# First version of a raw Bass kernel for the conditional projection, top-4 router, shared FFN and sparsely dispatched expert FFN, with hand-written semaphores on all five engines

A Trainium2 kernel in raw Bass, reviewed for correctness before it was run.

## The reference

~~~python
import numpy as np
import jax
import jax.numpy as jnp
def _softmax(x, axis=-1):
    return jax.nn.softmax(x, axis=axis)
def _gelu(x):
    return jax.nn.gelu(x, approximate=True)
def _silu(x):
    return jax.nn.silu(x)
def _sigmoid(x):
    return jax.nn.sigmoid(x)
def _layernorm(x, axis=-1, eps=1e-05):
    m = jnp.mean(x, axis=axis, keepdims=True)
    v = jnp.var(x, axis=axis, keepdims=True)
    return (x - m) / jnp.sqrt(v + eps)
def _scatter_add(tgt, idx, src, axis=0):
    return tgt.at[idx].add(src)
def _segment_sum(src, seg, n):
    return jax.ops.segment_sum(src, seg, n)
kernel_name = 'mk_adaln_ffn_d1_seqx_r8_8c658a'
def setup_inputs(seed: int=0):
    np.random.seed(seed)
    _w = jnp.asarray
    def _rec_inputs():
        import jax
        import jax.numpy as jnp
        _rk = jax.random.key(seed)
        x = 7.22e-05 + 1 * jax.random.normal(jax.random.fold_in(_rk, 1), (8, 128, 512), jnp.float32)
        _lenS = 128 - jax.random.randint(jax.random.fold_in(_rk, 7), (8,), 0, max(1, 128 // 4) + 1, jnp.int32)
        _lenS2 = 128 - jax.random.randint(jax.random.fold_in(_rk, 8), (8,), 0, max(1, 128 // 4) + 1, jnp.int32)
        condB_coeff = 0.00219231 + 0.0100837 * jax.random.normal(jax.random.fold_in(_rk, 11), (8,), jnp.float32)
        _validS = jnp.arange(128)[None, :] < _lenS[:, None]
        _validS2 = jnp.arange(128)[None, :] < _lenS2[:, None]
        _causal = jnp.tril(jnp.ones((128, 128), dtype=bool))
        mask_Bx4096x4096_ik1 = jnp.where(jnp.ones((8, 512, 512), dtype=bool), 1, 0).astype(jnp.int32)
        return (x, condB_coeff, mask_Bx4096x4096_ik1)
    x, condB_coeff, mask_Bx4096x4096_ik1 = _rec_inputs()
    def _L0_cond_setup():
        import jax, jax.numpy as jnp
        import numpy as np
        B, S, D_IN, D_OUT = (4, 64, 512, 512)
        key = jax.random.key(seed)
        k1, k2, k3, k4, k5 = jax.random.split(key, 5)
        hidden_states = jax.random.normal(k1, (B, S, D_IN), dtype=jnp.float32)
        W = jax.random.normal(k2, (D_OUT, D_IN), dtype=jnp.float32) * 0.02
        b = jax.random.normal(k3, (D_OUT,), dtype=jnp.float32) * 0.02
        coeff = jax.random.normal(k4, (B,), dtype=jnp.float32) * 0.01
        mask = jax.random.randint(k5, (B, D_IN, D_OUT), 0, 2, dtype=jnp.int32)
        return {'hidden_states': hidden_states, 'W': W, 'b': b, 'coeff': coeff, 'mask': mask}
    _L0_cond_all = _L0_cond_setup()
    _L0_cond_in = {k: v for k, v in _L0_cond_all.items() if k in ('W', 'b')}
    del _L0_cond_all
    def _L0_ffn_setup():
        import jax, jax.numpy as jnp
        import numpy as np
        H = 512
        I = 256
        E = 16
        TOPK = 4
        SI = 256
        key = jax.random.key(seed)
        ks = jax.random.split(key, 9)
        s = 0.02
        return {'hidden_states': jax.random.normal(ks[0], (2, 256, H), dtype=jnp.float32), 'gate_w': jax.random.normal(ks[1], (E, H), dtype=jnp.float32) * s, 'bias': jnp.zeros((E,), dtype=jnp.float32), 'Wg': jax.random.normal(ks[2], (E, I, H), dtype=jnp.float32) * s, 'Wu': jax.random.normal(ks[3], (E, I, H), dtype=jnp.float32) * s, 'Wd': jax.random.normal(ks[4], (E, H, I), dtype=jnp.float32) * s, 'Sg': jax.random.normal(ks[5], (SI, H), dtype=jnp.float32) * s, 'Su': jax.random.normal(ks[6], (SI, H), dtype=jnp.float32) * s, 'Sd': jax.random.normal(ks[7], (H, SI), dtype=jnp.float32) * s}
    _L0_ffn_all = _L0_ffn_setup()
    _L0_ffn_in = {k: v for k, v in _L0_ffn_all.items() if k in ('gate_w', 'bias', 'Wg', 'Wu', 'Wd', 'Sg', 'Su', 'Sd')}
    del _L0_ffn_all
    return {'x': x, 'condB_coeff': condB_coeff, 'mask_Bx4096x4096_ik1': mask_Bx4096x4096_ik1, 'L0_cond_W': _L0_cond_in['W'], 'L0_cond_b': _L0_cond_in['b'], 'L0_ffn_gate_w': _L0_ffn_in['gate_w'], 'L0_ffn_bias': _L0_ffn_in['bias'], 'L0_ffn_Wg': _L0_ffn_in['Wg'], 'L0_ffn_Wu': _L0_ffn_in['Wu'], 'L0_ffn_Wd': _L0_ffn_in['Wd'], 'L0_ffn_Sg': _L0_ffn_in['Sg'], 'L0_ffn_Su': _L0_ffn_in['Su'], 'L0_ffn_Sd': _L0_ffn_in['Sd']}
def reference(x, condB_coeff, mask_Bx4096x4096_ik1, L0_cond_W, L0_cond_b, L0_ffn_gate_w, L0_ffn_bias, L0_ffn_Wg, L0_ffn_Wu, L0_ffn_Wd, L0_ffn_Sg, L0_ffn_Su, L0_ffn_Sd):
    import jax
    import jax.numpy as jnp
    def _L0_cond_ref(hidden_states, W, b, coeff, mask):
        import jax, jax.numpy as jnp
        import numpy as np
        B, S, D_IN, D_OUT = (4, 64, 512, 512)
        output = jnp.einsum('bsi,oi->bso', hidden_states, W) + b
        sign = (2 * mask - 1).astype(hidden_states.dtype)
        diff = jnp.einsum('bsi,bio->bso', hidden_states, sign)
        return output + diff * coeff[:, None, None]
    def _L0_ffn_ref(hidden_states, gate_w, bias, Wg, Wu, Wd, Sg, Su, Sd):
        import jax, jax.numpy as jnp
        import numpy as np
        H = 512
        I = 256
        E = 16
        TOPK = 4
        SI = 256
        orig_shape = hidden_states.shape
        x = hidden_states.reshape(-1, orig_shape[-1])
        scores = jax.nn.sigmoid(x @ gate_w.T) + bias
        topk_w, topk_idx = jax.lax.top_k(scores, TOPK)
        topk_w = topk_w / (jnp.sum(topk_w, axis=-1, keepdims=True) + 1e-20)
        cw = jnp.sum(jax.nn.one_hot(topk_idx, E, dtype=x.dtype) * topk_w[..., None], axis=1)
        g = jnp.einsum('th,eih->eti', x, Wg)
        u = jnp.einsum('th,eih->eti', x, Wu)
        z = jax.nn.silu(g) * u
        zw = z * cw.T[:, :, None]
        out = jnp.einsum('eti,ehi->th', zw, Wd)
        out = out + jax.nn.silu(x @ Sg.T) * (x @ Su.T) @ Sd.T
        return out.reshape(orig_shape)
    x = x + _L0_ffn_ref(_L0_cond_ref(x, L0_cond_W, L0_cond_b, condB_coeff, mask_Bx4096x4096_ik1), L0_ffn_gate_w, L0_ffn_bias, L0_ffn_Wg, L0_ffn_Wu, L0_ffn_Wd, L0_ffn_Sg, L0_ffn_Su, L0_ffn_Sd)
    return x
_drawn_inputs = setup_inputs
def setup_inputs(seed=0):
    import zlib
    import numpy as np
    out = dict(_drawn_inputs(seed))
    spreads = {'L0_ffn_bias': (0.0, 0.8)}
    factors = {'condB_coeff': 6.352,
     'L0_cond_W': 4.691,
     'L0_cond_b': 8.0,
     'L0_ffn_gate_w': 8.0,
     'L0_ffn_Wg': 8.0,
     'L0_ffn_Wu': 8.0,
     'L0_ffn_Wd': 8.0,
     'L0_ffn_Sg': 4.187,
     'L0_ffn_Su': 4.095,
     'L0_ffn_Sd': 4.143}
    for name, (base, spread) in spreads.items():
        noise = np.random.default_rng([zlib.crc32(name.encode()), seed]).standard_normal(out[name].shape)
        drawn = base * np.exp(spread * noise) if base else spread * noise
        out[name] = jnp.asarray(drawn.astype(out[name].dtype))
    for name, factor in factors.items():
        out[name] = (out[name] * factor).astype(out[name].dtype)
    return out
~~~

## The kernel

A first version; none has passed the check yet.

The kernel computes the conditioned projection, the sigmoid top-4 gate and the shared FFN over eight 128-token tiles. It then runs the experts only on the tokens routed to them, packed into 32 to 47 slots of 128 rows. Slot lists are built on chip with one-hot matmuls, rows are gathered from DRAM and weighted results are scatter-added into the residual sum. Every large product uses a float32r high and low split to stay close to fp32. The software pipeline is meant to run from the shared tiles straight into the expert slots, with runtime branches for the slot count and the weight changes.

~~~python
from contextlib import ExitStack
import concourse.bass as bass
from concourse import mybir
F32 = mybir.dt.float32
F32R = mybir.dt.float32r
BF16 = mybir.dt.bfloat16
I32 = mybir.dt.int32
U32 = mybir.dt.uint32
ALU = mybir.AluOpType
ACT = mybir.ActivationFunctionType
AX_X = mybir.AxisListType.X
P = 128
LOG_P = 7
TOPK = 4
WORD_BITS = 24
MARK = 64
def const_layout(E, n_slots):
    return {
        "ident": P, "before": P, "ones": P, "column": P, "slot": n_slots, "power": n_slots,
        "expert": E, "upto": E * E, "below": E * E, "run": E + 2, "token1": 1, "trash": 1,
    }
def adaln_ffn(nc, xT, x, coeff, mask, WT, bias_cond, gateT, bias_gate, WguT, WdT, SguT, SdT, consts, out):
    n_tiles = xT.shape[0]
    H = x.shape[2]
    KH = H // P
    E = gateT.shape[2]
    KI = WdT.shape[2]
    I = KI * P
    NT = n_tiles * P
    ROW = H + E
    MIN_SLOTS = TOPK * n_tiles
    MAX_SLOTS = MIN_SLOTS + E - 1
    NS = 2 * WORD_BITS
    assert MAX_SLOTS <= NS
    SH = n_tiles
    with ExitStack() as ctx:
        def sb(name, shape, dt=F32):
            return ctx.enter_context(nc.sbuf_tensor(name, shape, dt))
        def bank(name):
            return ctx.enter_context(nc.psum_tensor(name, [P, 512], F32))
        def sem(name):
            return ctx.enter_context(nc.semaphore(name))
        h_rows = nc.dram_tensor("h_rows", [NT, ROW], F32, kind="Internal").ap()
        sums = nc.dram_tensor("sums", [NT + P, H], F32, kind="Internal").ap()
        raw_gu = [sb(f"raw_gu{i}", [P, KH, 2 * I]) for i in range(2)]
        raw_d = [sb(f"raw_d{i}", [P, KI, H]) for i in range(2)]
        gu_hi = sb("gu_hi", [P, 2, KH, 2 * I], F32R)
        gu_lo = sb("gu_lo", [P, 2, KH, 2 * I], F32R)
        d_hi = sb("d_hi", [P, 2, KI, H], F32R)
        d_lo = sb("d_lo", [P, 2, KI, H], F32R)
        raw_mask = sb("raw_mask", [P, 2, KH * H], I32)
        sign = [sb(f"sign{i}", [P, KH, H], F32R) for i in range(2)]
        raw_xT = [sb(f"raw_xT{i}", [P, KH, P]) for i in range(2)]
        xT_hi = [sb(f"xT_hi{i}", [P, KH, P], F32R) for i in range(2)]
        xT_lo = [sb(f"xT_lo{i}", [P, KH, P], F32R) for i in range(2)]
        h_nat = [sb(f"h_nat{i}", [P, H]) for i in range(2)]
        hT_hi = sb("hT_hi", [P, n_tiles, KH, P], F32R)
        hT_lo = sb("hT_lo", [P, n_tiles, KH, P], F32R)
        b_cond = sb("b_cond", [P, H])
        c_col = sb("c_col", [P, n_tiles])
        x_nat = [t[:].rearrange("p k n -> p (k n)") for t in raw_xT]
        xg = [sb(f"xg{i}", [P, ROW]) for i in range(2)]
        silu = [sb(f"silu{i}", [P, I]) for i in range(2)]
        zT_hi = [sb(f"zT_hi{i}", [P, KI, P], F32R) for i in range(2)]
        zT_lo = [sb(f"zT_lo{i}", [P, KI, P], F32R) for i in range(2)]
        y = h_nat
        layout = const_layout(E, NS)
        k_all = sb("k_all", [P, sum(layout.values())])
        const, at = {}, 0
        for name, width in layout.items():
            const[name] = k_all[:, at:at + width]
            at += width
        before_r = sb("before_r", [P, P], F32R)
        ones_r = sb("ones_r", [P, P], F32R)
        column_b = sb("column_b", [P, P], BF16)
        slot_b = sb("slot_b", [P, NS, E], BF16)
        raw_gate = sb("raw_gate", [P, KH, E])
        gate_hi = sb("gate_hi", [P, KH, E], F32R)
        gate_lo = sb("gate_lo", [P, KH, E], F32R)
        b_gate = sb("b_gate", [P, E])
        scores = sb("scores", [P, n_tiles, E])
        top8 = sb("top8", [P, n_tiles, 8])
        idx8 = sb("idx8", [P, n_tiles, 8], U32)
        idxf = sb("idxf", [P, n_tiles, 8])
        wsum = sb("wsum", [P, n_tiles])
        winv = sb("winv", [P, n_tiles])
        wk = sb("wk", [P, n_tiles, TOPK])
        cw = sb("cw", [P, n_tiles, E])
        sel = sb("sel", [P, n_tiles, E], F32R)
        sel_all = sb("sel_all", [P, E], F32R)
        pos_i = sb("pos_i", [P, n_tiles * E], I32)
        sl_i = sb("sl_i", [P, n_tiles * E], I32)
        col_f = sb("col_f", [P, n_tiles, E])
        sl_f = sb("sl_f", [P, n_tiles, E])
        sl_b = sb("sl_b", [P, n_tiles, E], BF16)
        nt_i = sb("nt_i", [P, E], I32)
        nt_f = sb("nt_f", [P, E])
        end_f = sb("end_f", [P, E])
        base_f = sb("base_f", [P, E])
        active = sb("active", [P, E])
        active_e = sb("active_e", [P, E])
        rank = sb("rank", [P, E])
        last_run = sb("last_run", [P, 1])
        run_f = sb("run_f", [P, NS])
        run_i = sb("run_i", [1, NS], I32)
        run_odd = sb("run_odd", [1, NS], I32)
        first = sb("first", [P, NS])
        first_i = sb("first_i", [1, NS], I32)
        flags = sb("flags", [P, 2, NS])
        runs_f = sb("runs_f", [P, E + 2])
        runs_i = sb("runs_i", [1, E + 2], I32)
        words_f = sb("words_f", [P, 8])
        words = sb("words", [1, 8], I32)
        hot_e = sb("hot_e", [P, NS, E], BF16)
        AV = sb("AV", [P, n_tiles, 2, NS, E], BF16)
        found = sb("found", [P, NS])
        pad = sb("pad", [P, NS])
        take_i = sb("take_i", [P, NS], U32)
        give_i = sb("give_i", [P, NS], U32)
        cw_row = sb("cw_row", [P, E])
        cw_col = sb("cw_col", [P, MAX_SLOTS])
        scratch = raw_mask[:].rearrange("p a b -> p (a b)")
        B = [scratch[:, i * NT // 2:(i + 1) * NT // 2].bitcast(BF16).rearrange("p (t c) -> p t c", t=n_tiles)
             for i in range(2)]
        def part(start, *shape):
            n = 1
            for d in shape:
                n *= d
            v = scratch[:, start:start + n].bitcast(F32)
            if len(shape) == 2:
                return v.rearrange("p (a b) -> p a b", a=shape[0])
            return v.rearrange("p (a b c) -> p a b c", a=shape[0], b=shape[1])
        hot = part(0, n_tiles, E, TOPK)
        hotw = part(n_tiles * E * TOPK, n_tiles, E, TOPK)
        ended = part(0, NS, E)
        ended_a = part(NS * E, NS, E)
        begun = part(2 * NS * E, NS, E)
        tri = part(3 * NS * E, E, E)
        at_run = part(3 * NS * E, E + 2, E)
        ps_a = [bank(f"ps_a{i}") for i in range(2)]
        ps_b = [bank(f"ps_b{i}") for i in range(2)]
        ps_t = [bank(f"ps_t{i}") for i in range(2)]
        ps_z = bank("ps_z")
        ps_g = bank("ps_g")
        (s_small, s_wst0, s_wst1, s_whi, s_wlo, s_xhi, s_xlo, s_sign, s_cond, s_h, s_hT, s_hThi, s_hTlo,
         s_gate, s_gwhi, s_gwlo, s_sig, s_cw, s_cwst, s_sel, s_pos, s_words, s_dve, s_B, s_list, s_idx,
         s_up, s_silu, s_zmul, s_zT, s_zhi, s_zlo, s_down, s_ysh, s_yex, s_trash,
         s_guhi, s_gulo, s_dhi, s_dlo, s_xgT, s_xghi, s_xglo, s_cwsel, s_scat, s_done, s_out, s_const) = [
            sem(n) for n in (
                "small wst0 wst1 whi wlo xhi xlo sign cond h hT hThi hTlo gate gwhi gwlo sig cw cwst sel pos "
                "words dve B list idx up silu zmul zT zhi zlo down ysh yex trash guhi gulo dhi dlo xgT xghi xglo "
                "cwsel scat done out const").split()]
        s_xT = [sem(f"xT{i}") for i in range(2)]
        s_hst = [sem(f"hst{i}") for i in range(2)]
        s_mask = [sem(f"mask{i}") for i in range(2)]
        s_xnat = [sem(f"xnat{i}") for i in range(2)]
        s_yst = [sem(f"yst{i}") for i in range(2)]
        s_raw = [sem(f"raw{i}") for i in range(2)]
        s_gath = [sem(f"gath{i}") for i in range(2)]
        N_SMALL = 5
        lists_after = {m: range(4 * (m - 1), 4 * m) for m in range(1, 5)}
        def slots(eng, body):
            count = [None]
            def step(s):
                def more(then, otherwise):
                    if s + 1 < MIN_SLOTS:
                        then()
                        step(s + 1)
                    elif s + 1 == MAX_SLOTS:
                        otherwise()
                    else:
                        with eng.If(count[0] > s + 1):
                            then()
                            step(s + 1)
                        with eng.Else():
                            otherwise()
                body(s, more)
            eng.wait_ge(s_words, 1)
            count[0] = eng.value_load(words[0:1, 0:1], min_val=MIN_SLOTS, max_val=MAX_SLOTS)
            step(0)
        def flag_words(eng, kind):
            return [eng.value_load(words[0:1, 1 + 2 * kind + i:2 + 2 * kind + i], min_val=0, max_val=(1 << WORD_BITS) - 1)
                    for i in range(2)]
        def flag(pair, s):
            return (pair[s // WORD_BITS] >> (s % WORD_BITS)) & 1
        block = ctx.enter_context(nc.Block())
        @block.sync
        def _(sp):
            def tile_in(t):
                if t >= 2:
                    sp.wait_ge(s_xhi, t - 1)
                    sp.wait_ge(s_xlo, t - 1)
                    sp.wait_ge(s_sign, t - 1)
                sp.dma_start(raw_xT[t % 2][:], xT[t]).then_inc(s_xT[t % 2], 16)
                sp.dma_start(raw_mask[:, t % 2, :], mask[t].rearrange("p k n -> p (k n)")).then_inc(s_mask[t % 2], 16)
            sp.dma_start(raw_xT[0][:], xT[0]).then_inc(s_xT[0], 16)
            sp.dma_start(raw_gu[0][:], WT).then_inc(s_wst0, 16)
            sp.dma_start(raw_mask[:, 0, :], mask[0].rearrange("p k n -> p (k n)")).then_inc(s_mask[0], 16)
            for dst, src in ((b_cond[:], bias_cond), (c_col[:], coeff), (raw_gate[:], gateT), (b_gate[:], bias_gate),
                             (k_all[:], consts)):
                sp.dma_start(dst, src).then_inc(s_small, 16)
            tile_in(1)
            for t in range(n_tiles):
                if t + 2 < n_tiles:
                    tile_in(t + 2)
                if t == 3:
                    sp.dma_start(raw_gu[1][:], SguT).then_inc(s_wst1, 16)
                    sp.dma_start(raw_d[1][:], SdT).then_inc(s_wst1, 16)
                sp.wait_ge(s_h, 2 * (t + 1))
                sp.dma_start(h_rows[t * P:(t + 1) * P, 0:H], h_nat[t % 2][:]).then_inc(s_hst[t % 2], 16)
            sp.wait_ge(s_cw, 1)
            sp.dma_start(h_rows.rearrange("(t p) c -> p t c", p=P)[:, :, H:ROW], cw[:]).then_inc(s_cwst, 16)
            def run_in(e1, i):
                sp.dma_start(raw_gu[i][:], WguT[bass.ds(e1 - 1, 1), :, :, :].rearrange("e p k n -> (e p) k n")).then_inc(s_raw[i], 16)
                sp.dma_start(raw_d[i][:], WdT[bass.ds(e1 - 1, 1), :, :, :].rearrange("e p k n -> (e p) k n")).then_inc(s_raw[i], 16)
            sp.wait_ge(s_words, 1)
            sp.wait_ge(s_whi, 2)
            sp.wait_ge(s_wlo, 2)
            for r in range(2):
                run_in(sp.value_load(runs_i[0:1, r:r + 1], min_val=1, max_val=E), r)
            def slot(s, more):
                with sp.If(sp.value_load(first_i[0:1, s:s + 1], min_val=0, max_val=1) > 0):
                    run = sp.value_load(run_i[0:1, s:s + 1], min_val=0, max_val=E - 1)
                    e1 = sp.value_load(runs_i[0:1, bass.ds(run + 2, 1)], min_val=0, max_val=E)
                    with sp.If(e1 > 0):
                        for q in (s_guhi, s_gulo, s_dhi, s_dlo):
                            sp.wait_ge(q, s + 1)
                        known = sp.value_load(runs_i[0:1, bass.ds(run + 2, 1)], min_val=1, max_val=E)
                        with sp.If((run & 1) > 0):
                            run_in(known, 1)
                        with sp.Else():
                            run_in(known, 0)
                more(lambda: None, lambda: None)
            slots(sp, slot)
            sp.wait_ge(s_done, 1)
            sp.dma_start(out.rearrange("t p h -> (t p) h"), sums[0:NT, :]).then_inc(s_out, 16)
            sp.wait_ge(s_out, 16)
        def gather(pool, s):
            if s >= 2:
                pool.wait_ge(s_xgT, s - 1)
                pool.wait_ge(s_cwsel, s - 1)
            pool.indirect_dma_start(xg[s % 2][:], None, h_rows, bass.IndirectOffsetOnAxis(ap=take_i[:, s:s + 1], axis=0))\
                .then_inc(s_gath[s % 2], 16)
        @block.gpsimd
        def _(pool):
            def split_lo(s):
                pool.wait_ge((s_wst0, s_wst1)[s], 16 * (1 + s))
                pool.wait_ge(s_whi, s + 1)
                last = pool.tensor_tensor(gu_lo[:, s], raw_gu[s][:], gu_hi[:, s], ALU.subtract)
                if s:
                    last = pool.tensor_tensor(d_lo[:, s], raw_d[s][:], d_hi[:, s], ALU.subtract)
                last.then_inc(s_wlo, 1)
            split_lo(0)
            for t in range(n_tiles):
                pool.wait_ge(s_mask[t % 2], 16 * (t // 2 + 1))
                if t >= 2:
                    pool.wait_ge(s_cond, t - 1)
                pool.tensor_scalar(sign[t % 2][:], raw_mask[:, t % 2, :], 2, -1, ALU.mult, ALU.add).then_inc(s_sign, 1)
                if t == 5:
                    split_lo(1)
            pool.wait_ge(s_small, 16 * N_SMALL)
            pool.dma_start(sums[NT:NT + P, :], b_cond[:]).then_inc(s_trash, 16)
            def residual_in(m):
                pool.dma_start(x_nat[m % 2], x[m]).then_inc(s_xnat[m % 2], 16)
            pool.wait_ge(s_xhi, n_tiles)
            pool.wait_ge(s_xlo, n_tiles)
            residual_in(0)
            residual_in(1)
            for m in range(SH):
                pool.wait_ge(s_ysh, m + 1)
                pool.dma_start(sums[m * P:(m + 1) * P, :], y[m % 2][:]).then_inc(s_yst[m % 2], 16)
                if m + 2 < SH:
                    residual_in(m + 2)
                if m == SH - 3:
                    pool.wait_ge(s_idx, 1)
                    for q in s_hst:
                        pool.wait_ge(q, 16 * (n_tiles // 2))
                    pool.wait_ge(s_cwst, 16)
                    for s in range(2):
                        gather(pool, s)
            pool.wait_ge(s_trash, 16)
            for i in range(2):
                pool.wait_ge(s_yst[i], 16 * (SH // 2))
            def scatter(s):
                pool.wait_ge(s_yex, s + 1)
                if s:
                    pool.wait_ge(s_scat, 16 * s)
                pool.indirect_dma_start(sums, bass.IndirectOffsetOnAxis(ap=give_i[:, s:s + 1], axis=0), y[s % 2][:], None,
                                        compute_op=ALU.add).then_inc(s_scat, 16)
            def slot(s, more):
                if s >= 2:
                    scatter(s - 2)
                def otherwise():
                    if s:
                        scatter(s - 1)
                    scatter(s)
                    pool.wait_ge(s_scat, 16 * (s + 1))
                    pool.sem_inc(s_done, 1)
                def then():
                    if 2 <= s + 1 < MAX_SLOTS:
                        gather(pool, s + 1)
                more(then, otherwise)
            slots(pool, slot)
        def raw_run_here(eng, s, i):
            run = eng.value_load(run_i[0:1, s:s + 1], min_val=0, max_val=E - 1)
            eng.wait_ge(s_raw[i], (((run + 1) >> 1) + 1) * 32)
        def split_next(eng, word, s, gu, done, counted, before):
            with eng.If(flag(word, s) > 0):
                eng.wait_ge(*before)
                odd = eng.value_load(run_odd[0:1, s:s + 1], min_val=0, max_val=1)
                with eng.If(odd > 0):
                    raw_run_here(eng, s, 0)
                    gu(0).then_inc(done, 1)
                with eng.Else():
                    raw_run_here(eng, s, 1)
                    gu(1).then_inc(done, 1)
            with eng.Else():
                eng.wait_ge(*counted)
                eng.sem_inc(done, 1)
        @block.scalar
        def _(act):
            def split_hi(s):
                act.wait_ge((s_wst0, s_wst1)[s], 16 * (1 + s))
                last = act.copy(gu_hi[:, s], raw_gu[s][:])
                if s:
                    last = act.copy(d_hi[:, s], raw_d[s][:])
                last.then_inc(s_whi, 1)
            def x_hi(t):
                act.wait_ge(s_xT[t % 2], 16 * (t // 2 + 1))
                if t >= 2:
                    act.wait_ge(s_cond, t - 1)
                act.copy(xT_hi[t % 2][:], raw_xT[t % 2][:]).then_inc(s_xhi, 1)
            x_hi(0)
            split_hi(0)
            act.wait_ge(s_small, 16 * N_SMALL)
            act.copy(gate_hi[:], raw_gate[:]).then_inc(s_gwhi, 1)
            for t in range(n_tiles):
                if t + 1 < n_tiles:
                    x_hi(t + 1)
                act.wait_ge(s_hT, t + 1)
                act.copy(hT_hi[:, t], ps_t[t % 2][:]).then_inc(s_hThi, 1)
                if t == 4:
                    split_hi(1)
            act.wait_ge(s_gate, n_tiles)
            act.activation(scores[:], ps_g[:, 0:n_tiles * E], ACT.Sigmoid).then_inc(s_sig, 1)
            def silu_of(m):
                act.wait_ge(s_up, m + 1)
                if m >= 2:
                    act.wait_ge(s_zT, m - 1)
                act.activation(silu[m % 2][:], ps_a[m % 2][:, 0:I], ACT.Silu).then_inc(s_silu, 1)
            def zT_hi_of(m):
                act.wait_ge(s_zT, m + 1)
                if m >= 2:
                    act.wait_ge(s_down, m - 1)
                act.copy(zT_hi[m % 2][:], ps_z[:, 0:I]).then_inc(s_zhi, 1)
            for m in range(SH):
                silu_of(m)
                if m:
                    zT_hi_of(m - 1)
                if m == 5:
                    act.wait_ge(s_raw[0], 32)
                    act.copy(gu_hi[:, 0], raw_gu[0][:]).then_inc(s_guhi, 1)
                    act.copy(d_hi[:, 0], raw_d[0][:]).then_inc(s_dhi, 1)
            zT_hi_of(SH - 1)
            def row_hi(s):
                act.wait_ge(s_xgT, s + 1)
                act.wait_ge(s_up, SH + s - 1)
                act.copy(xT_hi[s % 2][:], ps_t[s % 2][:]).then_inc(s_xghi, 1)
            def weighted(s):
                act.wait_ge(s_down, SH + s + 1)
                act.wait_ge(s_cwsel, s + 1)
                if s < 2:
                    act.wait_ge(s_yst[s % 2], 16 * (SH // 2))
                else:
                    act.wait_ge(s_scat, 16 * (s - 1))
                act.activation(y[s % 2][:], ps_b[s % 2][:], ACT.Copy, scale=cw_col[:, s:s + 1]).then_inc(s_yex, 1)
            row_hi(0)
            act.wait_ge(s_words, 1)
            word = flag_words(act, 0)
            def slot(s, more):
                if s >= 2:
                    weighted(s - 2)
                if s:
                    split_next(act, word, s - 1, lambda i: act.copy(d_hi[:, i], raw_d[i][:]), s_dhi,
                               (s_silu, SH + s), (s_down, SH + s - 1))
                    zT_hi_of(SH + s - 1)
                def rest():
                    split_next(act, word, s, lambda i: act.copy(gu_hi[:, i], raw_gu[i][:]), s_guhi,
                               (s_silu, SH + s), (s_up, SH + s))
                    silu_of(SH + s)
                def then():
                    row_hi(s + 1)
                    rest()
                def otherwise():
                    silu_of(SH + s)
                    weighted(s - 1)
                    zT_hi_of(SH + s)
                    weighted(s)
                more(then, otherwise)
            slots(act, slot)
        @block.vector
        def _(dve):
            step = [0]
            def link(ins):
                step[0] += 1
                ins.then_inc(s_dve, 1)
            def linked():
                dve.wait_ge(s_dve, step[0])
            def chain(ins):
                link(ins)
                linked()
            dve.wait_ge(s_xT[0], 16)
            def x_lo(t):
                dve.wait_ge(s_xhi, t + 1)
                if t >= 2:
                    dve.wait_ge(s_cond, t - 1)
                dve.tensor_tensor(xT_lo[t % 2][:], raw_xT[t % 2][:], xT_hi[t % 2][:], ALU.subtract).then_inc(s_xlo, 1)
            x_lo(0)
            dve.wait_ge(s_gwhi, 1)
            dve.tensor_tensor(gate_lo[:], raw_gate[:], gate_hi[:], ALU.subtract).then_inc(s_gwlo, 1)
            link(dve.tensor_copy(before_r[:], const["before"]))
            link(dve.tensor_copy(ones_r[:], const["ones"]))
            link(dve.tensor_copy(column_b[:], const["column"]))
            link(dve.tensor_scalar(slot_b[:], const["slot"].unsqueeze(2).broadcast_to([P, NS, E]), float(MARK), None, ALU.add))
            for t in range(n_tiles):
                if t + 1 < n_tiles:
                    x_lo(t + 1)
                dve.wait_ge(s_cond, t + 1)
                dve.wait_ge(s_small, 16 * N_SMALL)
                if t >= 2:
                    dve.wait_ge(s_hT, t - 1)
                    dve.wait_ge(s_hst[t % 2], 16 * (t // 2))
                dve.scalar_tensor_tensor(h_nat[t % 2][:], ps_b[t % 2][:], c_col[:, t:t + 1], b_cond[:],
                                         ALU.mult, ALU.add).then_inc(s_h, 1)
                dve.wait_ge(s_h, 2 * t + 1)
                dve.tensor_tensor(h_nat[t % 2][:], h_nat[t % 2][:], ps_a[t % 2][:], ALU.add).then_inc(s_h, 1)
                dve.wait_ge(s_hThi, t + 1)
                dve.tensor_tensor(hT_lo[:, t], ps_t[t % 2][:], hT_hi[:, t], ALU.subtract).then_inc(s_hTlo, 1)
            dve.wait_ge(s_sig, 1)
            dve.wait_ge(s_sign, n_tiles)
            chain(dve.tensor_tensor(scores[:], scores[:], b_gate[:].unsqueeze(1).broadcast_to([P, n_tiles, E]), ALU.add))
            for t in range(n_tiles):
                link(dve.max(top8[:, t, :], scores[:, t, :]))
            linked()
            for t in range(n_tiles):
                link(dve.max_index(idx8[:, t, :], top8[:, t, :], scores[:, t, :]))
            link(dve.tensor_reduce(wsum[:], top8[:, :, 0:TOPK], AX_X, ALU.add))
            linked()
            link(dve.tensor_copy(idxf[:], idx8[:]))
            chain(dve.tensor_scalar(winv[:], wsum[:], 1e-20, None, ALU.add))
            for t in range(n_tiles):
                link(dve.tensor_tensor(hot[:, t], idxf[:, t, 0:TOPK].unsqueeze(1).broadcast_to([P, E, TOPK]),
                                       const["expert"].unsqueeze(2).broadcast_to([P, E, TOPK]), ALU.is_equal))
            link(dve.reciprocal(wsum[:], winv[:]))
            linked()
            with nc.allow_low_precision(reason="0 and 1"):
                dve.tensor_reduce(sel[:], hot, AX_X, ALU.add).then_inc(s_sel, 1)
            link(dve.tensor_tensor(wk[:], top8[:, :, 0:TOPK], wsum[:].unsqueeze(2).broadcast_to([P, n_tiles, TOPK]), ALU.mult))
            dve.wait_ge(s_sel, 1)
            with nc.allow_low_precision(reason="counts up to the number of tiles"):
                dve.tensor_reduce(sel_all[:], sel[:].bitcast(F32).rearrange("p t e -> p e t"), AX_X, ALU.add).then_inc(s_sel, 1)
            linked()
            for t in range(n_tiles):
                link(dve.tensor_tensor(hotw[:, t], hot[:, t], wk[:, t].unsqueeze(1).broadcast_to([P, E, TOPK]), ALU.mult))
            linked()
            dve.tensor_reduce(cw[:], hotw, AX_X, ALU.add).then_inc(s_cw, 1)
            dve.wait_ge(s_cw, 1)
            def zmul(m):
                dve.wait_ge(s_silu, m + 1)
                dve.tensor_tensor(silu[m % 2][:], silu[m % 2][:], ps_a[m % 2][:, I:2 * I], ALU.mult).then_inc(s_zmul, 1)
            def zT_lo_of(m):
                dve.wait_ge(s_zhi, m + 1)
                if m >= 2:
                    dve.wait_ge(s_down, m - 1)
                dve.tensor_tensor(zT_lo[m % 2][:], ps_z[:, 0:I], zT_hi[m % 2][:], ALU.subtract).then_inc(s_zlo, 1)
            def shared_out(m):
                dve.wait_ge(s_down, m + 1)
                dve.wait_ge(s_xnat[m % 2], 16 * (m // 2 + 1))
                dve.wait_ge(s_hst[m % 2], 16 * (n_tiles // 2))
                if m >= 2:
                    dve.wait_ge(s_yst[m % 2], 16 * (m // 2))
                dve.tensor_tensor(y[m % 2][:], x_nat[m % 2], ps_b[m % 2][:], ALU.add).then_inc(s_ysh, 1)
            def tables():
                dve.wait_ge(s_pos, 1)
                pos, counts = ps_g[:, 0:n_tiles * E], ps_g[:, n_tiles * E:n_tiles * E + E]
                link(dve.tensor_copy(pos_i[:], pos))
                chain(dve.tensor_scalar(nt_i[:], counts, float(P - 1), None, ALU.add))
                chain(dve.tensor_scalar(nt_i[:], nt_i[:], LOG_P, None, ALU.arith_shift_right))
                chain(dve.tensor_copy(nt_f[:], nt_i[:]))
                by_e = [P, E, E]
                upto = const["upto"].rearrange("p (a b) -> p a b", a=E)
                below = const["below"].rearrange("p (a b) -> p a b", a=E)
                chain(dve.tensor_tensor(tri, nt_f[:].unsqueeze(1).broadcast_to(by_e), upto, ALU.mult))
                link(dve.tensor_scalar(active[:], nt_f[:], 1.0, None, ALU.min))
                chain(dve.tensor_reduce(end_f[:], tri, AX_X, ALU.add))
                link(dve.tensor_tensor(base_f[:], end_f[:], nt_f[:], ALU.subtract))
                chain(dve.tensor_tensor(tri, active[:].unsqueeze(1).broadcast_to(by_e), below, ALU.mult))
                by_s = [P, NS, E]
                slot_of = const["slot"].unsqueeze(2).broadcast_to(by_s)
                link(dve.tensor_tensor(ended, slot_of, end_f[:].unsqueeze(1).broadcast_to(by_s), ALU.is_ge))
                chain(dve.tensor_reduce(rank[:], tri, AX_X, ALU.add))
                link(dve.tensor_tensor(ended_a, ended, active[:].unsqueeze(1).broadcast_to(by_s), ALU.mult))
                link(dve.tensor_tensor(active_e[:], active[:], const["expert"], ALU.mult))
                link(dve.tensor_tensor(begun, slot_of, base_f[:].unsqueeze(1).broadcast_to(by_s), ALU.is_ge))
                linked()
                by_r = [P, E + 2, E]
                link(dve.tensor_tensor(active_e[:], active_e[:], active[:], ALU.add))
                link(dve.tensor_reduce(run_f[:], ended_a, AX_X, ALU.add))
                link(dve.tensor_tensor(at_run, rank[:].unsqueeze(1).broadcast_to(by_r),
                                       const["run"].unsqueeze(2).broadcast_to(by_r), ALU.is_equal))
                link(dve.scalar_tensor_tensor(last_run[:], active[:, E - 1:E], -1.0, rank[:, E - 1:E], ALU.add, ALU.add))
                linked()
                link(dve.tensor_tensor(at_run, at_run, active_e[:].unsqueeze(1).broadcast_to(by_r), ALU.mult))
                link(dve.memset(first[:, 0:1], 1.0))
                link(dve.tensor_tensor(first[:, 1:NS], run_f[:, 1:NS], run_f[:, 0:NS - 1], ALU.not_equal))
                link(dve.tensor_copy(run_i[:], run_f[0:1, :]))
                linked()
                link(dve.tensor_reduce(runs_f[:], at_run, AX_X, ALU.add))
                link(dve.tensor_scalar(run_odd[:], run_i[:], 1, None, ALU.bitwise_and))
                link(dve.tensor_copy(first_i[:], first[0:1, :]))
                link(dve.tensor_scalar(flags[:, 0, :], run_f[:], last_run[:, 0:1], None, ALU.is_lt))
                linked()
                link(dve.tensor_copy(runs_i[:], runs_f[0:1, :]))
                link(dve.tensor_tensor(flags[:, 0, :], flags[:, 0, :], first[:], ALU.mult))
                link(dve.tensor_copy(flags[0:1, 1, :], run_odd[:]))
                linked()
                chain(dve.tensor_tensor(flags[0:1], flags[0:1], const["power"][0:1].unsqueeze(1).broadcast_to([1, 2, NS]), ALU.mult))
                link(dve.tensor_copy(words_f[0:1, 0:1], end_f[0:1, E - 1:E]))
                chain(dve.tensor_reduce(words_f[0:1, 1:5], flags[0:1].rearrange("p k (w b) -> p (k w) b", w=2), AX_X, ALU.add))
                dve.tensor_copy(words[0:1, 0:5], words_f[0:1, 0:5]).then_inc(s_words, 1)
            def places():
                link(dve.tensor_tensor(hot_e[:], begun, ended, ALU.subtract))
                chain(dve.tensor_scalar(sl_i[:], pos_i[:], LOG_P, None, ALU.arith_shift_right))
                link(dve.tensor_copy(sl_f[:], sl_i[:]))
                chain(dve.tensor_scalar(pos_i[:], pos_i[:], P - 1, None, ALU.bitwise_and))
                link(dve.tensor_copy(col_f[:], pos_i[:]))
                chain(dve.tensor_tensor(sl_f[:], sl_f[:], base_f[:].unsqueeze(1).broadcast_to([P, n_tiles, E]), ALU.add))
                chain(dve.scalar_tensor_tensor(sl_b[:], sel[:].bitcast(F32), float(MARK), sl_f[:], ALU.mult, ALU.add))
                for t in range(n_tiles):
                    link(dve.tensor_tensor(AV[:, t, 1], sl_b[:, t].unsqueeze(1).broadcast_to([P, NS, E]), slot_b[:], ALU.is_equal))
                linked()
                for t in range(n_tiles):
                    link(dve.tensor_scalar(AV[:, t, 0], AV[:, t, 1], const["token1"], None, ALU.mult))
                linked()
                for t in range(n_tiles):
                    link(dve.tensor_scalar(AV[:, t, 1], AV[:, t, 1], float(t), None, ALU.mult))
                linked()
            def columns(e):
                if e >= 2:
                    dve.wait_ge(s_list, e - 1)
                for t in range(n_tiles):
                    last = dve.tensor_scalar(B[e % 2][:, t, :], column_b[:], col_f[:, t, e:e + 1], None, ALU.is_equal)
                last.then_inc(s_B, 1)
            def indices():
                dve.wait_ge(s_list, E)
                chain(dve.tensor_copy(pad[:], ps_g[:, 0:NS]))
                chain(dve.scalar_tensor_tensor(found[:], ps_g[:, NS:2 * NS], float(P), pad[:], ALU.mult, ALU.add))
                link(dve.tensor_scalar(pad[:], found[:], 0.0, const["trash"], ALU.is_equal, ALU.mult))
                chain(dve.tensor_scalar(found[:], found[:], -1.0, None, ALU.add))
                link(dve.tensor_scalar(take_i[:], found[:], 0.0, None, ALU.max))
                link(dve.tensor_tensor(give_i[:], found[:], pad[:], ALU.add))
                linked()
                dve.memset(cw_row[:, 0:1], 0.0).then_inc(s_idx, 1)
            for m in range(SH):
                zmul(m)
                if m:
                    zT_lo_of(m - 1)
                    shared_out(m - 1)
                if m == 0:
                    tables()
                if m == 1:
                    places()
                if m in lists_after:
                    for e in lists_after[m]:
                        columns(e)
                if m == 4:
                    indices()
                if m == 5:
                    dve.wait_ge(s_guhi, 1)
                    dve.tensor_tensor(gu_lo[:, 0], raw_gu[0][:], gu_hi[:, 0], ALU.subtract).then_inc(s_gulo, 1)
                    dve.wait_ge(s_dhi, 1)
                    dve.tensor_tensor(d_lo[:, 0], raw_d[0][:], d_hi[:, 0], ALU.subtract).then_inc(s_dlo, 1)
            zT_lo_of(SH - 1)
            shared_out(SH - 1)
            def row_lo(s):
                dve.wait_ge(s_gath[s % 2], 16 * (s // 2 + 1))
                if s:
                    dve.wait_ge(s_cwsel, s)
                dve.tensor_tensor_reduce(cw_row[:], xg[s % 2][:, H:ROW], hot_e[:, s, :], 1.0, 0.0, ALU.mult, ALU.add,
                                         cw_col[:, s:s + 1]).then_inc(s_cwsel, 1)
                dve.wait_ge(s_xghi, s + 1)
                dve.wait_ge(s_up, SH + s - 1)
                dve.tensor_tensor(xT_lo[s % 2][:], ps_t[s % 2][:], xT_hi[s % 2][:], ALU.subtract).then_inc(s_xglo, 1)
            row_lo(0)
            word = flag_words(dve, 0)
            def less(i, lo, raw, hi, done, s):
                dve.wait_ge(done, s)
                return dve.tensor_tensor(lo[:, i], raw[i][:], hi[:, i], ALU.subtract)
            def slot(s, more):
                if s:
                    split_next(dve, word, s - 1, lambda i: less(i, d_lo, raw_d, d_hi, s_dhi, s + 1), s_dlo,
                               (s_zmul, SH + s), (s_down, SH + s - 1))
                    zT_lo_of(SH + s - 1)
                def then():
                    row_lo(s + 1)
                    split_next(dve, word, s, lambda i: less(i, gu_lo, raw_gu, gu_hi, s_guhi, s + 2), s_gulo,
                               (s_zmul, SH + s), (s_up, SH + s))
                    zmul(SH + s)
                def otherwise():
                    zmul(SH + s)
                    zT_lo_of(SH + s)
                more(then, otherwise)
            slots(dve, slot)
        @block.tensor
        def _(pe):
            def product(dst, pairs, which=None):
                n = len(pairs)
                for i in which or range(n):
                    lhs, rhs = pairs[i]
                    last = pe.matmul(dst, lhs, rhs, start=(i == 0), stop=(i == n - 1))
                return last
            def three(lhi, llo, rhi, rlo, chunks):
                hi = [(lhi[:, k], r(k)) for k in range(chunks) for r in (rhi, rlo)]
                return hi + [(llo[:, k], rhi(k)) for k in range(chunks)]
            def fixed(w, *at):
                return lambda k: w[(slice(None),) + at + (k,)]
            def cond(t):
                pe.wait_ge(s_xhi, t + 1)
                pe.wait_ge(s_xlo, t + 1)
                pe.wait_ge(s_whi, 1)
                pe.wait_ge(s_wlo, 1)
                if t >= 2:
                    pe.wait_ge(s_h, 2 * (t - 1))
                i = t % 2
                product(ps_a[i][:], three(xT_hi[i], xT_lo[i], fixed(gu_hi, 0), fixed(gu_lo, 0), KH))
                pe.wait_ge(s_sign, t + 1)
                product(ps_b[i][:], [(h[i][:, k], sign[i][:, k]) for h in (xT_hi, xT_lo) for k in range(KH)]).then_inc(s_cond, 1)
            def turn(t):
                pe.wait_ge(s_h, 2 * (t + 1))
                pe.wait_ge(s_small, 16 * N_SMALL)
                if t >= 2:
                    pe.wait_ge(s_hTlo, t - 1)
                for k in range(KH):
                    last = pe.transpose(ps_t[t % 2][:, k * P:(k + 1) * P], h_nat[t % 2][:, k * P:(k + 1) * P], const["ident"])
                last.then_inc(s_hT, 1)
            def gate(t):
                pe.wait_ge(s_hThi, t + 1)
                pe.wait_ge(s_hTlo, t + 1)
                pe.wait_ge(s_gwlo, 1)
                product(ps_g[:, t * E:(t + 1) * E], three(hT_hi[:, t], hT_lo[:, t], fixed(gate_hi), fixed(gate_lo), KH))\
                    .then_inc(s_gate, 1)
            for t in range(n_tiles + 2):
                if t < n_tiles:
                    cond(t)
                if 1 <= t <= n_tiles:
                    turn(t - 1)
                if t >= 2:
                    gate(t - 2)
            UP = 3 * KH
            THIRDS = [range(0, UP // 3), range(UP // 3, 2 * UP // 3), range(2 * UP // 3, UP)]
            def up_pairs(m, gh, gl):
                if m < SH:
                    return three(hT_hi[:, m], hT_lo[:, m], gh, gl, KH)
                i = m % 2
                return three(xT_hi[i], xT_lo[i], gh, gl, KH)
            def up(m, pairs, part):
                if part == 0 and m >= 2:
                    pe.wait_ge(s_zmul, m - 1)
                last = product(ps_a[m % 2][:], pairs, THIRDS[part])
                if part == 2:
                    last.then_inc(s_up, 1)
            def turn_z(m):
                pe.wait_ge(s_zmul, m + 1)
                if m:
                    pe.wait_ge(s_zlo, m)
                for k in range(KI):
                    last = pe.transpose(ps_z[:, k * P:(k + 1) * P], silu[m % 2][:, k * P:(k + 1) * P], const["ident"])
                last.then_inc(s_zT, 1)
            def down(m, dh, dl):
                pe.wait_ge(s_zhi, m + 1)
                pe.wait_ge(s_zlo, m + 1)
                if 2 <= m < SH + 2:
                    pe.wait_ge(s_ysh, m - 1)
                elif m >= SH + 2:
                    pe.wait_ge(s_yex, m - SH - 1)
                product(ps_b[m % 2][:], three(zT_hi[m % 2], zT_lo[m % 2], dh, dl, KI)).then_inc(s_down, 1)
            def positions():
                pe.wait_ge(s_sel, 2)
                pe.wait_ge(s_sig, 1)
                pe.wait_ge(s_dve, 2)
                flat = sel[:].rearrange("p t e -> p (t e)")
                for t in range(n_tiles - 1):
                    n = n_tiles - 1 - t
                    pe.matmul(ps_g[:, (t + 1) * E:n_tiles * E], ones_r[:], sel[:, t:t + 1, :].broadcast_to([P, n, E]),
                              start=(t == 0), stop=False, skip_group_check=True)
                pe.matmul(ps_g[:, 0:n_tiles * E], before_r[:], flat, start=False, stop=True, skip_group_check=True)
                pe.matmul(ps_g[:, n_tiles * E:n_tiles * E + E], ones_r[:], sel_all[:], start=True, stop=True,
                          skip_group_check=True).then_inc(s_pos, 1)
            def make_list(e):
                pe.wait_ge(s_B, e + 1)
                for t in range(n_tiles):
                    last = pe.matmul(ps_g[:, 0:2 * NS], B[e % 2][:, t, :], AV[:, t, :, :, e],
                                     start=(e == 0 and t == 0), stop=(e == E - 1 and t == n_tiles - 1))
                last.then_inc(s_list, 1)
            def turn_rows(s):
                pe.wait_ge(s_gath[s % 2], 16 * (s // 2 + 1))
                if s >= 2:
                    pe.wait_ge(s_xglo, s - 1)
                for k in range(KH):
                    last = pe.transpose(ps_t[s % 2][:, k * P:(k + 1) * P], xg[s % 2][:, k * P:(k + 1) * P], const["ident"])
                last.then_inc(s_xgT, 1)
            pe.wait_ge(s_h, 2 * n_tiles)
            pe.wait_ge(s_hTlo, n_tiles)
            pe.wait_ge(s_whi, 2)
            pe.wait_ge(s_wlo, 2)
            sh_gu = (fixed(gu_hi, 1), fixed(gu_lo, 1))
            sh_d = (fixed(d_hi, 1), fixed(d_lo, 1))
            for m in range(SH):
                pairs = up_pairs(m, *sh_gu)
                up(m, pairs, 0)
                if m:
                    turn_z(m - 1)
                up(m, pairs, 1)
                if m == SH - 1:
                    turn_rows(0)
                up(m, pairs, 2)
                if m:
                    down(m - 1, *sh_d)
                if m == 0:
                    positions()
                for e in lists_after.get(m, ()):
                    make_list(e)
            pe.wait_ge(s_words, 1)
            odd_words = flag_words(pe, 1)
            def run_weights(s):
                odd = flag(odd_words, s)
                g = pe.snap(odd * (KH * 2 * I), min_val=0, max_val=KH * 2 * I)
                d = pe.snap(odd * (KI * H), min_val=0, max_val=KI * H)
                def moving(w, base, n):
                    flat = w[:].rearrange("p w k n -> p (w k n)")
                    return lambda k: flat[:, bass.ds(base + k * n, n)]
                return ((moving(gu_hi, g, 2 * I), moving(gu_lo, g, 2 * I)), (moving(d_hi, d, H), moving(d_lo, d, H)))
            d_of = {-1: sh_d}
            def slot(s, more):
                gu_w, d_of[s] = run_weights(s)
                pe.wait_ge(s_guhi, s + 1)
                pe.wait_ge(s_gulo, s + 1)
                pe.wait_ge(s_xghi, s + 1)
                pe.wait_ge(s_xglo, s + 1)
                m = SH + s
                pairs = up_pairs(m, *gu_w)
                up(m, pairs, 0)
                turn_z(m - 1)
                up(m, pairs, 1)
                def last_part():
                    up(m, pairs, 2)
                    if s:
                        pe.wait_ge(s_dhi, s)
                        pe.wait_ge(s_dlo, s)
                    down(m - 1, *d_of[s - 1])
                def then():
                    turn_rows(s + 1)
                    last_part()
                def otherwise():
                    last_part()
                    turn_z(m)
                    pe.wait_ge(s_dhi, s + 1)
                    pe.wait_ge(s_dlo, s + 1)
                    down(m, *d_of[s])
                more(then, otherwise)
            slots(pe, slot)
def kernel(x, condB_coeff, mask_Bx4096x4096_ik1, L0_cond_W, L0_cond_b, L0_ffn_gate_w, L0_ffn_bias,
           L0_ffn_Wg, L0_ffn_Wu, L0_ffn_Wd, L0_ffn_Sg, L0_ffn_Su, L0_ffn_Sd):
    import numpy as np
    import concourse.bacc as bacc
    from concourse.bass_utils import run_bass_kernel_spmd
    def rows(a):
        a = np.asarray(a)
        a = a.reshape(*a.shape[:-2], a.shape[-2] // P, P, a.shape[-1])
        return np.ascontiguousarray(np.swapaxes(a, -3, -2))
    def turned(a):
        return rows(np.swapaxes(np.asarray(a), -1, -2))
    def spread(a):
        return np.ascontiguousarray(np.broadcast_to(np.asarray(a), (P, a.shape[0])))
    def constants(E, n_tokens):
        i, n = np.arange(P), 2 * WORD_BITS
        e = np.arange(E)
        row = {
            "ident": i[:, None] == i, "before": i[:, None] < i, "ones": np.ones((P, P)), "column": i,
            "slot": np.arange(n), "power": 2.0 ** (np.arange(n) % WORD_BITS), "expert": e,
            "upto": (e[None] <= e[:, None]).ravel(), "below": (e[None] < e[:, None]).ravel(),
            "run": np.arange(E + 2), "token1": i[:, None] + 1, "trash": n_tokens + 1 + i[:, None],
        }
        return np.concatenate([np.broadcast_to(row[k], (P, w)).astype(np.float32)
                               for k, w in const_layout(E, n).items()], axis=1)
    arrays = {
        "xT": turned(x),
        "x": np.ascontiguousarray(x),
        "coeff": spread(condB_coeff),
        "mask": rows(mask_Bx4096x4096_ik1),
        "WT": turned(L0_cond_W),
        "bias_cond": spread(L0_cond_b),
        "gateT": turned(L0_ffn_gate_w),
        "bias_gate": spread(L0_ffn_bias),
        "WguT": turned(np.concatenate([np.asarray(L0_ffn_Wg), np.asarray(L0_ffn_Wu)], axis=1)),
        "WdT": turned(L0_ffn_Wd),
        "SguT": turned(np.concatenate([np.asarray(L0_ffn_Sg), np.asarray(L0_ffn_Su)], axis=0)),
        "SdT": turned(L0_ffn_Sd),
        "consts": constants(L0_ffn_gate_w.shape[0], x.shape[0] * x.shape[1]),
    }
    nc = bacc.Bacc("TRN2", target_bir_lowering=False, num_devices=1)
    args = [nc.dram_tensor(n, a.shape, mybir.dt.from_np(a.dtype), kind="ExternalInput").ap() for n, a in arrays.items()]
    out = nc.dram_tensor("out", x.shape, F32, kind="ExternalOutput").ap()
    adaln_ffn(nc, *args, out)
    r = run_bass_kernel_spmd(nc, [arrays], core_ids=[0])
    return r.results[0]["out"]
~~~

## The check

The check is the build for the chip, then a run in the instruction-level simulator with its race detector on. The run must end, and the outputs must be finite and agree with the reference within bounds. The ways it can end:

A. it passes
B. a data race: two accesses to the same memory (SBUF, PSUM or DRAM) that nothing orders, a PSUM bank conflict among them
C. a semaphore race: a wait that different increments can meet, or an increment or clear that is not ordered with a wait and can change what the wait sees
D. deadlock or hang: instructions wait on each other for ever, whether the build finds the cycle, the simulator stops, or the run times out
E. NaN or inf turns up in an output or on the way
F. wrong values: finite, but they differ from the reference by more than the check allows
G. a read of memory that was never written or still holds another tile's data, or an access out of bounds
H. the build refuses the kernel: no space, an operand or instruction that the hardware rules do not allow, or a check of the builder such as low-precision accumulation
I. the chip stops the program with an error

## The review, before the run

**Least trusted place: the hand-over from the last shared tile (m = 7) to expert slot 0.** The waits, engine by engine:

- **PE.** The `for m in range(SH)` loop calls `turn_z(m - 1)` only for m = 1..7, so tiles 0..6 are turned and `s_zT` stands at 7. `turn_z(7)` and `down(7)` are issued inside `slot(0)`. That slot first executes `pe.wait_ge(s_xghi, s + 1)` and `pe.wait_ge(s_xglo, s + 1)`, both for value 1.
- **ACT.** The only producer of the first `s_xghi` is `row_hi(0)`. In program order it follows `zT_hi_of(SH - 1)`, which executes `act.wait_ge(s_zT, m + 1)`, that is 8. The eighth increment is `turn_z(7)`, behind PE's wait on `s_xghi`. This closes a cycle.
- **DVE.** The first `s_xglo` comes from `row_lo(0)`, after `zT_lo_of(SH - 1)` and `shared_out(SH - 1)`. Those need `s_zhi` at 8 and `s_down` at 8. `down(7)` is in `last_part()` of PE's slot 0. This is a second cycle, independent of the first.
- **Pool.** It also stops, at `pool.wait_ge(s_ysh, 8)`.

No data-dependent branch avoids this. `step(0)` runs `body(0, ...)` unconditionally, and no other call gives the first `s_xghi` or `s_xglo`. Later slots are ordered correctly: `then()` issues `row_hi(s + 1)` and `row_lo(s + 1)` before `silu_of(SH + s)` and the z split. Only the first transition has the reverse order.

**Earlier phases, which must run for the hang to appear first**

- Input tiles: `tile_in(t)` waits for `s_xhi`, `s_xlo` and `s_sign` at t-1, so both raw buffers are free. Each parity semaphore has one load in flight.
- `h_nat`: its rewrite waits for `s_hT >= t-1` and `s_hst >= 16*(t//2)`. The in-place add waits for `s_h >= 2t+1`. Safe.
- PSUM `ps_a`, `ps_b`, `ps_t` and `ps_z`: each reuse waits for the last reader (`s_h`, `s_zmul`, `s_ysh`, `s_hTlo`, `s_zlo`). ACT and DVE reads of a bank are chained through `s_hThi`, `s_silu` and `s_zhi`.
- `ps_g`: the gate groups are sequential, and `positions()` waits for `s_sig`. Its first start matmul clears the whole bank's bits, as the Trainium skill's "PSUM — Partial Sum Buffer" states. Columns 0:16 are therefore overwritten by the `before_r` matmul and the rest accumulate. The counts then start a new group without losing data.
- Scratch over `raw_mask`: `s_sign >= 8` precedes `hot`, `s_cw` precedes `ended`, and `hot_e` is chained before `B`. Ranges end at 2592 of 4096 words.
- `make_list` and `columns` alternate through `s_B` and `s_list`; no cycle at m = 1..4.
- `turn_rows(0)` at m = 7 needs `s_gath[0]`. Pool issues that gather after `s_ysh >= 6`, which PE's m = 6 makes reachable.
- Weights of run 0: `s_raw[0] >= 32` counts both loads. `gu_hi[:, 0]` is free because ACT has waited for `s_gate`.

**Smaller doubts**

- SBUF adds up to about 210.5 KB per partition. The usable space is about 208 KiB (about 212,800 bytes), so it fits narrowly.
- Many compute operands pair 2-D with 3-D shapes, such as `hT_hi[:, t]` with `ps_t[t % 2][:]`. Element counts agree, but a strict builder could refuse them.
- In `indices()`, `found` is read for `pad` and rewritten in place with no wait between. This is a write after read on one engine.
- Numerics: slot marks up to 111 and tokens up to 128 are exact in bf16. Flag words stay below 2^24. The three-product split is ample.

Chances: A 2%, B 5%, C 2%, D 78%, E 1%, F 2%, G 2%, H 7%, I 1%.

Forecast: D

## The result

The version deadlocked.

~~~text
DeadlockException: Deadlock detected!
simulate(): machine quiescent with 5 timeline(s) still parked — deadlock:
  core 0 I-11947: parked on SemWait { wait: SyncWait { sync_type: semaphore, id: 130, ant_name: Some("zhi"), wait_mode: sem_ge_imm, wait_value: Some(8), wait_reg: None }, receive_overhead_ns: 11 }
  core 0 I-19103: parked on SemWait { wait: SyncWait { sync_type: semaphore, id: 141, ant_name: Some("xghi"), wait_mode: sem_ge_imm, wait_value: Some(1), wait_reg: None }, receive_overhead_ns: 12 }
  core 0 I-290: parked on SemWait { wait: SyncWait { sync_type: semaphore, id: 136, ant_name: Some("guhi"), wait_mode: sem_ge_imm, wait_value: Some(2), wait_reg: None }, receive_overhead_ns: 0 }
  core 0 I-4246: parked on SemWait { wait: SyncWait { sync_type: semaphore, id: 133, ant_name: Some("ysh"), wait_mode: sem_ge_imm, wait_value: Some(8), wait_reg: None }, receive_overhead_ns: 8 }
  core 0 I-5055: parked on SemWait { wait: SyncWait { sync_type: semaphore, id: 129, ant_name: Some("zT"), wait_mode: sem_ge_imm, wait_value: Some(8), wait_reg: None }, receive_overhead_ns: 4 }
  Core 0: PE waits for ACT, ACT waits for PE.
  The program has branches, so an instruction said to be still to come may never run.
  Core 0: PE is stuck at I-19103 (EventSemaphore, just before kernel.py:620): xghi (Sem141) is 0 and must be >= 1. ACT I-5059 (TensorCopy, kernel.py:368) would add 1, but comes 3 instructions after I-5055, where ACT is stuck; 46 more instructions would add to it.
  Core 0: ACT is stuck at I-5055 (EventSemaphore, just before kernel.py:355): zT (Sem129) is 7 and must be >= 8. PE I-19129 (Matmult, kernel.py:677) would add 1, but comes 12 instructions after I-19103, where PE is stuck; 62 more instructions would add to it.
  Core 0: SP is stuck at I-290 (EventSemaphore, just before kernel.py:228): guhi (Sem136) is 1 and must be >= 2. ACT I-5126 (TensorCopy, kernel.py:388) would add 1, but comes 25 instructions after I-5055, where ACT is stuck; 137 more instructions would add to it.
  Core 0: PL is stuck at I-4246 (DMACopy, kernel.py:271): ysh (Sem133) is 7 and must be >= 8. DVE I-11953 (TensorTensor, kernel.py:482) would add 1, but comes 4 instructions after I-11947, where DVE is stuck.
  Core 0: DVE is stuck at I-11947 (EventSemaphore, just before kernel.py:475): zhi (Sem130) is 7 and must be >= 8. ACT I-5056 (TensorCopy, kernel.py:355) would add 1, but comes 1 instruction after I-5055, where ACT is stuck; 62 more instructions would add to it.
~~~

## The repair

A later version passed the same check. Against the failing version:

~~~diff
--- before.py
+++ after.py
@@ -361,7 +361,6 @@
                     act.wait_ge(s_raw[0], 32)
                     act.copy(gu_hi[:, 0], raw_gu[0][:]).then_inc(s_guhi, 1)
                     act.copy(d_hi[:, 0], raw_d[0][:]).then_inc(s_dhi, 1)
-            zT_hi_of(SH - 1)
             def row_hi(s):
                 act.wait_ge(s_xgT, s + 1)
                 act.wait_ge(s_up, SH + s - 1)
@@ -383,7 +382,7 @@
                 if s:
                     split_next(act, word, s - 1, lambda i: act.copy(d_hi[:, i], raw_d[i][:]), s_dhi,
                                (s_silu, SH + s), (s_down, SH + s - 1))
-                    zT_hi_of(SH + s - 1)
+                zT_hi_of(SH + s - 1)
                 def rest():
                     split_next(act, word, s, lambda i: act.copy(gu_hi[:, i], raw_gu[i][:]), s_guhi,
                                (s_silu, SH + s), (s_up, SH + s))
@@ -580,8 +579,6 @@
                     dve.tensor_tensor(gu_lo[:, 0], raw_gu[0][:], gu_hi[:, 0], ALU.subtract).then_inc(s_gulo, 1)
                     dve.wait_ge(s_dhi, 1)
                     dve.tensor_tensor(d_lo[:, 0], raw_d[0][:], d_hi[:, 0], ALU.subtract).then_inc(s_dlo, 1)
-            zT_lo_of(SH - 1)
-            shared_out(SH - 1)
             def row_lo(s):
                 dve.wait_ge(s_gath[s % 2], 16 * (s // 2 + 1))
                 if s:
@@ -600,12 +597,14 @@
                 if s:
                     split_next(dve, word, s - 1, lambda i: less(i, d_lo, raw_d, d_hi, s_dhi, s + 1), s_dlo,
                                (s_zmul, SH + s), (s_down, SH + s - 1))
-                    zT_lo_of(SH + s - 1)
+                zT_lo_of(SH + s - 1)
                 def then():
                     row_lo(s + 1)
                     split_next(dve, word, s, lambda i: less(i, gu_lo, raw_gu, gu_hi, s_guhi, s + 2), s_gulo,
                                (s_zmul, SH + s), (s_up, SH + s))
                     zmul(SH + s)
+                    if s == 0:
+                        shared_out(SH - 1)
                 def otherwise():
                     zmul(SH + s)
                     zT_lo_of(SH + s)
~~~

## Which parts matter

Each of these was run through the same check:

- only the part of the repair at lines 364 to 364 (from `zT_hi_of(SH - 1)`) of the failing version: deadlocked, as before
- only the part of the repair at lines 386 to 386 (from `zT_hi_of(SH + s - 1)`) of the failing version: deadlocked, as before
- only the part of the repair at lines 583 to 584 (from `zT_lo_of(SH - 1)`) of the failing version: deadlocked, as before
- only the part of the repair at lines 603 to 603 (from `zT_lo_of(SH + s - 1)`) of the failing version: deadlocked, as before
- only the part of the repair at lines 609 to 609 (from `def otherwise():`) of the failing version: deadlocked, as before
- the repair without its part at lines 364 to 364 (from `zT_hi_of(SH - 1)`) of the failing version: deadlocked, as before

## Why

The fault is an order reversal at the hand-over from the last shared tile (m = 7, since `SH` is 8) to expert slot 0. It is in the ACT and DVE programs, set against the PE program.

**PE order.** The shared loop calls `turn_z(m - 1)` and `down(m - 1, *sh_d)` under `if m:`, so for m = 1 to 7. That is seven of each, for tiles 0 to 6. `turn_rows(0)` runs at m = 7. Then `slot(0)` executes `pe.wait_ge(s_xghi, s + 1)` and `pe.wait_ge(s_xglo, s + 1)`. Only after both come `up(m, pairs, 0)`, `turn_z(m - 1)` (the eighth `s_zT`) and, in `last_part()`, the eighth `down`.

**ACT order.** `zT_hi_of(SH - 1)`, which opens with `act.wait_ge(s_zT, m + 1)` for value 8, stands before `row_hi(0)`, which gives the first `s_xghi`.

**Cycle 1.** PE is the waiter on `s_xghi`; its holder `row_hi(0)` is behind ACT's wait on `s_zT`. The eighth `s_zT` is behind PE's wait. The message says the same: `xghi (Sem141) is 0 and must be >= 1` and `zT (Sem129) is 7 and must be >= 8`.

**Cycle 2.** DVE runs `zT_lo_of(SH - 1)` and `shared_out(SH - 1)` before `row_lo(0)`, which gives the first `s_xglo`. `zT_lo_of(7)` needs `s_zhi` at 8, which ACT gives only after the eighth `s_zT`. `shared_out(7)` needs `s_down` at 8. PE produces both the eighth `s_zT` and the eighth `s_down` only after its wait on `s_xglo`.

**The other engines.** DVE is parked at `zhi (Sem130) is 7 and must be >= 8`. The tool names only the PE–ACT cycle, because PE stops one wait earlier. Pool waits for the eighth `s_ysh`, from `shared_out(7)`. SP waits for `s_guhi` at 2; its wait is `sp.wait_ge(q, s + 1)`, so it has reached slot 1. Both are bystanders.

No data avoids this. `MIN_SLOTS` is 32, so slot 0 always runs and always takes `then()`.

**The repair.** It lets `row_hi(0)` and `row_lo(0)` run first.
- ACT: the call at line 364 goes. Line 386 leaves its `if s:`, so `slot(0)` makes the call, after `row_hi(0)`.
- DVE: lines 583 to 584 go. Line 603 leaves its `if s:`. `shared_out(SH - 1)` moves into `then()` for s = 0, after `zmul(SH + s)`.

The order becomes possible: `row_hi(0)` and `row_lo(0)` release PE. Its `turn_z(7)` then releases ACT's `zT_hi_of(7)`, which releases DVE's `zT_lo_of(7)`, then `down(7)`, then `shared_out(7)`. This is a cure. No wait was dropped, the same work is done in another order, and the later version passed the whole check, values included.

**What the runs decide.** No single part is enough, and the repair without line 364 still deadlocks, so within this repair that removal is necessary. Leaving out any one of the other four parts was not run.

By the code each is needed. Without 386 or 603, `down(7)` lacks the eighth `s_zhi` or `s_zlo`. Without 583 to 584, cycle 2 remains. Without the addition at 609, `s_ysh` stays at 7 and Pool never leaves its loop. No line of the diff is unrelated.

Cycle 2 has not been isolated by a run. Line 364 alone also takes away the eighth `zT_hi_of` at its place, and the two ACT parts together without the DVE parts were not run. The output of the part runs is not shown.

## On a chip

The kernel would hang on a chip too, ending in an execution timeout, because the waits are the kernel's own semaphores and the missing increments stand behind them in in-order programs. This rests on the code and on the Trainium skill's "Debugging Trainium Hangs", which names an unsatisfiable set of semaphore waits as a cause of hangs; no chip run is shown.

## The review in hindsight

The review was right in cause and letter. The deciding step was counting `turn_z(m - 1)` over m = 1..7, which leaves `s_zT` at 7. It then set PE's `slot(0)` waits beside ACT's order, with `zT_hi_of(SH - 1)` before `row_hi(0)`. The message shows exactly those two values.

It also saw that DVE has the same reversal through `row_lo(0)`, and the repair does reorder DVE as well. The tool did not list that cycle, because PE stops one wait earlier. The review further checked that no branch could skip slot 0.

One small gap: it named Pool as another stopped engine and left out SP, which was parked on `s_guhi` at 2. SP is not in either cycle, so nothing in the forecast depended on it.

## What to carry to other kernels

Where a software-pipelined loop hands over to a second loop, write out the last trip of the first and the first trip of the second for every engine. Check that each engine orders the tail of the old work and the head of the new work the same way. Count increments over the real trip range: a call under `if m:` with index m - 1 leaves its last increment to the code after the loop. Where that code first waits for another engine, check that the other engine gives what is awaited before its own epilogue waits for the full count. When two engines share the reversal, the message may name only one cycle; here no single part of the repair was enough.
